# A change to a kernel

A Trainium2 kernel in raw Bass for eight cores. Each change is traced through the code before it is run; then its result is given, and at the end why.

## The inputs

From the reference program:

~~~python
kernel_name = 'mk_lm_tower_d2_tok_ids256_r4_a35104'
~~~

The reference program's inputs, by name, type and shape, before any split over the cores:

~~~text
x: int32 [16, 512]
itok_BS_0_255: int32 [16, 512]
itok_BS_0_511: int32 [16, 512]
itok_BS_0_127: int32 [16, 512]
itok_BS_0_63: int32 [16, 512]
itok_BS_0_3: int32 [16, 512]
L0_tok_E_et: float32 [64, 16]
L0_tok_E_fc: float32 [64, 16]
L0_tok_E_sc: float32 [128, 16]
L0_tok_E_of: float32 [128, 16]
L0_tok_E_tt: float32 [64, 16]
L0_tok_E_rc: float32 [4, 16]
L0_tok_W: float32 [64, 96]
L0_tok_b: float32 [64]
L0_tok_gamma: float32 [64]
L0_tok_beta: float32 [64]
L0_attn_fwd_log_real: float32 [64]
L0_attn_fwd_imag: float32 [64]
L0_attn_fwd_log_Delta: float32 [64]
L0_attn_fwd_B_real: float32 [64, 64]
L0_attn_fwd_B_imag: float32 [64, 64]
L0_attn_fwd_C_real: float32 [64, 64]
L0_attn_fwd_C_imag: float32 [64, 64]
L0_attn_fwd_D: float32 [64]
L0_attn_bwd_log_real: float32 [64]
L0_attn_bwd_imag: float32 [64]
L0_attn_bwd_log_Delta: float32 [64]
L0_attn_bwd_B_real: float32 [64, 64]
L0_attn_bwd_B_imag: float32 [64, 64]
L0_attn_bwd_C_real: float32 [64, 64]
L0_attn_bwd_C_imag: float32 [64, 64]
L0_attn_bwd_D: float32 [64]
L0_ffn_Wq_pk: float32 [64, 512]
L0_ffn_pk_keys: float32 [2, 64, 8, 32]
L0_ffn_Wq: float32 [64, 512]
L0_ffn_keys_table: float32 [32768, 64]
L0_ffn_values_table: float32 [32768, 64]
L0_ffn_Wo: float32 [512, 64]
L1_attn_qkv_w: float32 [64, 192]
L1_attn_qkv_b: float32 [192]
L1_attn_proj_w: float32 [64, 64]
L1_attn_proj_b: float32 [64]
L1_ffn_router_w: float32 [8, 64]
L1_ffn_w1: float32 [8, 64, 64]
L1_ffn_b1: float32 [8, 64]
L1_ffn_w2: float32 [8, 64, 64]
L1_ffn_b2: float32 [8, 64]
~~~

## The kernel

This version passes the check below. Parts that the changes do not touch are left out, as marked.

~~~python
from contextlib import ExitStack
import numpy as np
import concourse.bass as bass
from concourse import mybir
F32 = mybir.dt.float32
F32R = mybir.dt.float32r
F16 = mybir.dt.float16
BF16 = mybir.dt.bfloat16
I32 = mybir.dt.int32
ALU = mybir.AluOpType
ACT = mybir.ActivationFunctionType
AX = mybir.AxisListType
P = 128
CORES = 8
BATCH, S, D = 16, 512, 64
B = BATCH // CORES
TT = S // P
NT = B * TT
# ... lines 19 to 23 left out
EMB = 96
H = 8
DK = 32
NK = 64
JT = NK * NK // P
TOPK = 16
SHIFT = 44.0
CAP = 2 * SHIFT
# ... lines 32 to 38 stand in the diff
TAIL_LOADS = 8
EXPERTS = 8
class Chain:
    def __init__(self, eng, sem, base=0):
        self.eng, self.sem, self.base, self.n = eng, sem, base, 0
    def add(self, ins):
        ins.then_inc(self.sem, 1)
        self.n += 1
        return self.base + self.n
    def after(self, count):
        self.eng.wait_ge(self.sem, count)
    def wait(self):
        self.after(self.base + self.n)
    def link(self, ins):
        self.add(ins)
        self.wait()
def warm_up(nc, k, n, out=7):
    for _ in range(n):
        nc.tensor.matmul(k["bank"][out][:, 0:P], k["ident"][:], k["ident"][:], start=True, stop=True)
def half_table(mem, i):
    tiles, at = slice(i * JT // 2, (i + 1) * JT // 2), slice(splits(i * JT // 2), splits((i + 1) * JT // 2))
    return (mem["table"][:, 0, tiles].rearrange("p (u s) d -> p u s d", s=GROUP)[:, :, 0:SPLIT],
            mem["thigh"][:, 0, at].rearrange("p (u s) d -> p u s d", s=SPLIT),
            mem["tlow"][:, 0, at].rearrange("p (u s) d -> p u s d", s=SPLIT))
def measure(nc, k, ch, g, to):
    norm, V = k["norm"], nc.vector
# ... lines 65 to 71 left out
    at = slice(g * TT, (g + 1) * TT)
    V.tensor_scalar(norm["var"][:, at], norm["mean_var"][:, at, 1], EPS, None, ALU.add).then_inc(norm["measured"], 1)
    ch.link(V.tensor_tensor(to[:, at, :], k["h"][:, at, :], bcast(norm["mean_var"][:, at, 0:1], [P, TT, D]), ALU.subtract))
def deviate(nc, k, act, turn, g):
    norm, at = k["norm"], slice(g * TT, (g + 1) * TT)
    act.wait_ge(norm["measured"], B * turn + g + 1)
    nc.scalar.activation(norm["std"][:, at], norm["var"][:, at], ACT.Sqrt).then_inc(norm["rooted"], 1)
def normalise(nc, k, e, ch, turn, g, to):
    norm, V, at = k["norm"], nc.vector, slice(g * TT, (g + 1) * TT)
    e.wait_ge(norm["rooted"], B * turn + g + 1)
    ch.link(V.reciprocal(norm["scale"][:, at], norm["std"][:, at]))
    return V.tensor_tensor(to[:, at, :], to[:, at, :], bcast(norm["scale"][:, at].unsqueeze(2), [P, TT, D]), ALU.mult)
def bcast(ap, shape):
    return ap.broadcast_to(shape)
def program(nc, io, out):
    with ExitStack() as ctx:
        def sb(name, shape, dt=F32, scope=ctx):
            return scope.enter_context(nc.sbuf_tensor(name, shape, dt))
        bank = [ctx.enter_context(nc.psum_tensor(f"bank{i}", [P, 512], F32)) for i in range(8)]
# ... lines 91 to 119 left out
        with ExitStack() as mem:
            k["mem"] = {
                "xt": sb("k_xt", [P, B * S], F32R, scope=mem),
                "keyhigh": sb("k_keyhigh", [P, H, 2 * NK], F32R, scope=mem),
                "keylow": sb("k_keylow", [P, H, 2 * NK], F32R, scope=mem),
# ... lines 125 to 134 left out
                "loaded": [mem.enter_context(nc.semaphore(f"k_table{i}")) for i in range(2)],
            }
            with ExitStack() as ssm:
                k["ssm"] = {
# ... lines 139 to 144 left out
                    "keyw": sb("keyw", [D, H, 2 * NK], scope=ssm),
# ... lines 146 to 154 left out
def front(nc, io, k):
    bank, ssm, mem, h, ident = k["bank"], k["ssm"], k["mem"], k["h"], k["ident"]
    COL, ROWTAB, INW, EMBED, KEYS = bank[0], bank[1], bank[2], bank[3:3 + B], bank[6:8]
    ANGLES = FINE + S // FINE
    POOL_HOT, ACT_HOT = (0, 1), (2, 3)
    with ExitStack() as c:
        def sb(name, shape, dt=F32):
            return c.enter_context(nc.sbuf_tensor(name, shape, dt))
# ... lines 163 to 193 left out
        keys = sb("keys", [DK, 2 * H, NK])
# ... lines 195 to 198 left out
        ones_ready, sums_ready, mean_ready, tern_ready, rowtab_ready, pieced, hot_pool, hot_act, off_ready, z_ready, z_copied = (
            sem(x) for x in ("ones", "sums", "mean", "tern", "rowtab", "pieced", "hotpool", "hotact", "off", "z", "copied"))
        rates, decays, radius, angles, sines, unit, inverse, coeff, g_ready, inw_ready, inw_copied = (
            sem(x) for x in ("rates", "decays", "radius", "angles", "sines", "unit", "inverse", "coeff", "g", "inw", "inwcopied"))
        merged, copied, masks, dve, pch, thigh, blank = (
            sem(x) for x in ("merged", "keycopied", "masks", "dve", "pch", "thigh", "blank"))
# ... lines 205 to 209 left out
        def fine(f):
            return bcast(trig[:, f, :, 0:FINE].unsqueeze(2), SHAPE)
        def coarse(f):
            return bcast(trig[:, f, :, FINE:].unsqueeze(3), SHAPE)
# ... lines 214 to 218 left out
        def _(sp):
# ... lines 220 to 223 left out
            for chn, parts in VOCAB.items():
                for which, first, n in parts:
                    sp.dma_start(ids[first:first + n, chn], bcast(io[f"id{which}"].unsqueeze(0), [n, B, S])).then_inc(ids_in, 16)
            for dst, src in ((wt[EMB:EMB + 1, :], io["w_bias"]), (tab[:], io["tables_t"])):
                sp.dma_start(dst, src).then_inc(tables_in, 16)
            for dst, src in ((ident[:], io["ident"]), (bx[:], io["ssm_b"]), (cx[:], io["ssm_c"]), (dx[:], io["ssm_d"]),
                             (sgn[:], io["sign_half"]), (ssm["gamma_beta"][:], io["gamma_beta"])):
                sp.dma_start(dst, src).then_inc(ssm_in, 16)
            for dst, src in ((wpk[:], io["wq_pk_t"]), (keys[:], io["pk_keys_t"])):
                sp.dma_start(dst, src).then_inc(keys_in, 16)
            for dst, src in ((mem["sel"][:], io["pair_sel"]), (mem["ident16"][:], io["ident16"]), (ssm["wq"][:], io["wq"]),
                             (mem["wo"][0:D], io["wo"]), (selz32[:], io["tile_sel"]), (causal[:], io["causal"])):
                sp.dma_start(dst, src).then_inc(consts_in, 16)
            tail = k["tail"]
            for dst, src in ((ssm["w2in"], "w2"), (tail["vmask"], "half_rows"), (tail["wqk"], "w_qk"),
                             (tail["wv"], "w_v"), (tail["wp"], "w_p"), (tail["hmask"], "head_rows"),
                             (tail["router"], "router_t"), (tail["w1"], "w1")):
                sp.dma_start(dst[:], io[src]).then_inc(tail["loaded"], 16)
# ... lines 242 to 245 left out
        def _(act):
            A = nc.scalar
            act.wait_ge(rates_in, 16)
            A.activation(v(LR), prm[:, :, 0], ACT.Exp).then_inc(rates, 1)
            A.activation(v(DEL), prm[:, :, 2], ACT.Exp).then_inc(rates, 1)
            act.wait_ge(decays, 2)
            A.activation(v(R), v(AD), ACT.Exp).then_inc(radius, 1)
            A.activation(ssm["decay"][:], v(AD), ACT.Exp).then_inc(radius, 1)
            act.wait_ge(ids_in, 7 * 16)
            for i, chn in enumerate(ACT_HOT):
                n = ROWS[chn]
                A.activation(off[0:n, i], ids[0:n, chn].rearrange("p b t -> p (b t)"), ACT.Abs, bias=rowid[0:n, chn:chn + 1],
                             scale=-1.0).then_inc(off_ready, 1)
                act.wait_ge(off_ready, i + 1)
                A.activation(hot[0:n, chn].rearrange("p b t -> p (b t)"), off[0:n, i], ACT.Relu, bias=1.0, scale=-1.0).then_inc(hot_act, 1)
            act.wait_ge(angles, 1)
            A.activation(trig[:].rearrange("p f d n -> p (f d n)"), ang[:].rearrange("p f d n -> p (f d n)"), ACT.Sin).then_inc(sines, 1)
            for b in range(B):
                act.wait_ge(z_ready, b + 1)
                A.activation(h[:, b * TT:(b + 1) * TT, :], EMBED[b][:, 0:TT * D].rearrange("p (t d) -> p t d", t=TT),
# ... lines 266 to 273 stand in the diff
            raw, high, _ = first_table(0)
            A.activation(high, raw, ACT.Copy).then_inc(thigh, 1)
            act.wait_ge(inw_ready, 1)
            A.activation(ssm["inw"][:], INW[0:D, :].rearrange("p (d j s) -> p d j s", d=2, j=2), ACT.Copy).then_inc(inw_copied, 1)
            for b in range(B):
                deviate(nc, k, act, AFFINE, b)
        @block.tensor
        def _(pe):
# ... lines 282 to 303 left out
            for i in range(2 * H):
                last = T_.matmul(KEYS[i // H][0:D, (i % H) * NK:(i % H + 1) * NK], wpk[:, i, :], keys[:, i, :],
# ... lines 306 to 314 left out
        def _(pool):
            G = nc.gpsimd
            ch = Chain(pool, pch)
            def tt(o, a, b, op):
                return ch.add(G.tensor_tensor(o, a, b, op))
            def ts(o, a, s1, s2, op0, op1=None):
                return ch.add(G.tensor_scalar(o, a, s1, s2, op0, op1) if op1 is not None else G.tensor_scalar(o, a, s1, s2, op0))
            G.memset(ones[:], 1.0).then_inc(ones_ready, 1)
            pool.wait_ge(ids_in, 7 * 16)
            for chn in POOL_HOT:
                n = ROWS[chn]
                G.tensor_scalar(hot[0:n, chn].rearrange("p b t -> p (b t)"), ids[0:n, chn].rearrange("p b t -> p (b t)"),
                                rowid[0:n, chn:chn + 1], None, ALU.is_equal).then_inc(hot_pool, 1)
            pool.wait_ge(consts_in, 6 * 16)
            G.tensor_copy(mem["cmask"][:], causal[:]).then_inc(masks, 1)
            pool.wait_ge(blank, 1)
            G.tensor_copy(mem["selz"][0:3 * TT], selz32[:]).then_inc(masks, 1)
            pool.wait_ge(ssm_in, 6 * 16)
            G.tensor_copy(k["identb"][:], ident[:]).then_inc(masks, 1)
            pool.wait_ge(inverse, 1)
# ... lines 335 to 351 left out
            tt(v(CR), v(T0), v(T1), ALU.subtract)
            tt(v(CI), v(T), v(U), ALU.add)
            ch.wait()
            G.tensor_scalar(v(SCI), v(CI), sgn[:, 0:1], None, ALU.mult).then_inc(coeff, 1)
            G.tensor_scalar(v(SCR), v(CR), sgn[:, 0:1], None, ALU.mult).then_inc(coeff, 1)
            outer2 = ids[:, 0:2].bitcast(F32)
            pool.wait_ge(hot_pool, len(POOL_HOT))
            ch.add(G.tensor_tensor(grid(outer2[:, 0]), coarse(0), fine(1), ALU.mult))
            ch.link(G.tensor_tensor(grid(outer2[:, 1]), coarse(1), fine(0), ALU.mult))
            ch.add(G.tensor_tensor(ssm["sin"][:], outer2[:, 0], outer2[:, 1], ALU.add))
            raw, high, low = first_table(0)
            pool.wait_ge(thigh, 1)
            ch.add(G.tensor_tensor(low, raw, high.bitcast(F32), ALU.subtract))
        @block.vector
        def _(e):
            ch = Chain(e, dve)
# ... lines 368 to 370 left out
            def tt(o, a, b, op):
                ch.link(V.tensor_tensor(o, a, b, op))
            def ts(o, a, s1, s2, op0, op1=None):
                ch.link(V.tensor_scalar(o, a, s1, s2, op0, op1) if op1 is not None else V.tensor_scalar(o, a, s1, s2, op0))
            def stt(o, a, s1, b, op0, op1):
                ch.link(V.scalar_tensor_tensor(o, a, s1, b, op0, op1))
# ... lines 377 to 384 left out
            ch.link(V.reciprocal(colsum[:, 3:4], colsum[:, 2:3]))
# ... lines 386 to 390 left out
            tt(tern[:], tern[:], wt[0:EMB, :], ALU.subtract)
# ... lines 392 to 398 left out
            tt(v(U), v(T), v(BD), ALU.subtract)
            tt(v(BHI), v(T), v(U), ALU.subtract)
            tt(v(BLO), v(BD), v(BHI), ALU.subtract)
            e.wait_ge(multiples_in, 16)
            many = bcast(multiple[:].unsqueeze(1), [P, 2, ANGLES])
# ... lines 404 to 420 left out
            for i, (src, dst) in enumerate(((rowtab[:], left[:, 0]), (left[:, 0], left[:, 1]), (left[:, 1], None))):
                V.tensor_copy(tabp[:, :, i, :], src).then_inc(pieced, 1)
                e.wait_ge(pieced, 2 * i + 1)
                if dst is not None:
                    V.tensor_tensor(dst, src, tabp[:, :, i, :], ALU.subtract).then_inc(pieced, 1)
# ... lines 426 to 430 left out
            V.reciprocal(v(DEN), v(DEN)).then_inc(inverse, 1)
# ... lines 432 to 435 left out
            V.tensor_tensor(trig[:], trig[:], bcast(norm[:].unsqueeze(1), [P, 2, 2, ANGLES]), ALU.mult).then_inc(unit, 1)
# ... lines 437 to 470 left out
def split_biases(nc, rows, b2, left, low, ch):
    G = nc.gpsimd
# ... lines 473 to 478 left out
def ssm_layer(nc, io, k):
    bank, h, ssm = k["bank"], k["h"], k["ssm"]
    with ExitStack() as c:
        def sb(name, shape, dt=F32):
            return c.enter_context(nc.sbuf_tensor(f"s_{name}", shape, dt))
# ... lines 484 to 490 left out
        both = sb("both", [P, 2, S])
# ... lines 492 to 500 left out
        def _(pe):
# ... lines 502 to 505 left out
            def inputs(g, j):
                pe.wait_ge(xs_ready, g + 1)
                for d in (1, 0):
                    for half in range(2):
                        pe.wait_ge(u_used, g * 4 + 2 * (1 - d) + half + 1)
                        nc.tensor.matmul(bank[1 + 2 * d + half][:], ssm["inw"][:, d, half, :], xs[:, j, :],
# ... lines 512 to 544 left out
        def _(act):
            def copy(g, j):
                act.wait_ge(turned_t, g + 1)
                nc.scalar.activation(xs[:, j, :], bank[0][0:D, :], ACT.Copy).then_inc(xs_ready, 1)
# ... lines 549 to 551 left out
            for half in range(2):
                rows = slice(half * D, (half + 1) * D)
                nc.scalar.activation(mem["keyhigh"][rows], ssm["keyw"][:], ACT.Copy).then_inc(highs, 1)
                nc.scalar.activation(mem["wqhigh"][rows], ssm["wq"][:], ACT.Copy).then_inc(highs, 1)
            raw, high, _ = half_table(mem, 1)
            nc.scalar.activation(high, raw, ACT.Copy).then_inc(highs, 1)
# ... lines 558 to 563 left out
        def _(pool):
            ch = Chain(pool, weights)
            tail = k["tail"]
            pool.wait_ge(tail["loaded"], TAIL_LOADS * 16)
            ch.add(nc.gpsimd.tensor_tensor(tail["w2"][:], bcast(ssm["w2in"][:].unsqueeze(2), [P, EXPERTS // 2, 2, D]),
                                           bcast(tail["vmask"][:].unsqueeze(1).unsqueeze(3), [P, EXPERTS // 2, 2, D]), ALU.mult))
            for g in range(B):
# ... lines 571 to 573 left out
                for half, table in enumerate(("cos", "sin")):
                    nc.gpsimd.tensor_tensor(back[:, g, 1, half, :], state[:, g, 1, :], along(table, 1), ALU.mult).then_inc(backed, 1)
            mem = k["mem"]
            raw, high, low = half_table(mem, 1)
            pool.wait_ge(highs, 5)
            for low, raw, high in ((mem["keylow"][0:D], ssm["keyw"][:], mem["keyhigh"][0:D]),
                                   (mem["wqlow"][0:D], ssm["wq"][:], mem["wqhigh"][0:D]), (low, raw, high)):
                ch.add(nc.gpsimd.tensor_tensor(low, raw, high.bitcast(F32), ALU.subtract))
        @block.vector
        def _(e):
            V = nc.vector
            ch = Chain(e, dve)
            e.sem_inc(u_used, 4)
            V.tensor_tensor(pair[:], k["ident"][:, 0:D], k["ident"][:, D:P], ALU.add).then_inc(pair_ready, 1)
            for g in range(B):
                for d in (1, 0):
                    for half, table in enumerate(("cos", "sin")):
                        e.wait_ge(u_ready, 4 * g + 2 * (1 - d) + half + 1)
                        if g and d and half == 0:
                            e.wait_ge(sums, g)
                        V.tensor_tensor(part[:, d, half, :], bank[1 + 2 * d + half][:], along(table, d),
# ... lines 595 to 598 left out
                V.tensor_tensor_scan(state[:, g, 0, :], bcast(ssm["decay"][:, 0:1], [P, S]), turned[:, 0, :], 0.0,
                                     ALU.mult, ALU.add).then_inc(scanned, 1)
                e.wait_ge(sums, g + 1)
                V.tensor_tensor_scan(state[:, g, 1, ::-1], bcast(ssm["decay"][:, 1:2], [P, S]), turned[:, 1, ::-1], 0.0,
                                     ALU.mult, ALU.add).then_inc(scanned, 1)
                e.wait_ge(scanned, 2 * g + 1)
                for half, table in enumerate(("cos", "sin")):
                    V.tensor_tensor(back[:, g, 0, half, :], state[:, g, 0, :], along(table, 0), ALU.mult).then_inc(backed_v, 1)
# ... lines 607 to 614 left out
def candidates():
    runs, at, a = [], 0, 0
    while a < TOPK:
        n = TOPK // (a + 1)
        m = sum(1 for x in range(a, TOPK) if TOPK // (x + 1) == n)
# ... lines 620 to 623 left out
def split(jp):
    return jp % GROUP < SPLIT
def splits(upto):
    return upto // GROUP * SPLIT + min(upto % GROUP, SPLIT)
def memory_turns(nc, io, k, t):
    bank, h, ident = k["bank"], k["h"], k["ident"]
    Z = bank[0:4]
    KV, SC, X, Y = bank[4:8]
    SC16, Y16 = SC[:].bitcast(F16), Y[:].bitcast(BF16)
    RUNS, NCAND = candidates()
    CANDS = len(RUNS) + 1
    N = H * B
    QUADS = JT // 4
    PER_TURN = splits(JT)
# ... lines 638 to 644 stand in the diff
        def sb(name, shape, dt=F32):
            return c.enter_context(nc.sbuf_tensor(f"k_{name}", shape, dt))
        def sem(name):
            return c.enter_context(nc.semaphore(f"k_{name}"))
        table, thigh, tlow, sel, ident16 = t["table"], t["thigh"], t["tlow"], t["sel"], t["ident16"]
        cmask, selz, identb = t["cmask"], t["selz"], k["identb"]
        halves = sb("halves", [P, TT, 5, 2, NK // 2], F16)
        pieces = sb("pieces", [P, 2, 4, S], F16)
        ew = sb("ew", [P, 4, S])
# ... lines 654 to 660 stand in the diff
        cand = sb("cand", [P, TT, NCAND])
# ... lines 662 to 669 stand in the diff
        zleft = sb("zleft", [P, 2, TT])
        zp = sb("zp", [P, 2, P // TT, TT], BF16)
        zr = sb("zr", [P, P], BF16)
        ks = sb("ks", [P, 2, S])
        qs = sb("qs", [P, B, S])
        vp = sb("vp", [P, TT, D])
        pr = sb("pr", [P, 2, S])
        pt = sb("pt", [P, S])
        peak = sb("peak", [P, TT])
# ... lines 679 to 685 stand in the diff
        block = c.enter_context(nc.Block())
        def VP(m):
            return Y if m < N - 1 else X
        def order(m, it):
            return it if m < N - 1 else TT - 1 - it
        def places(m, it):
            if m < N - 1:
                return X, Y, Y, pr[:, it % 2], pt[:]
            return Z[it], (KV, SC)[it % 2], (X, Y)[it % 2], ew[:, it], wt[:, it]
# ... lines 695 to 698 left out
        def high_ready(eng, g):
            n, jp = tile_at(g)
            on_vector = len([x for x in VECTOR_HIGH if x < jp])
            if jp in VECTOR_HIGH:
                eng.wait_ge(s["vhigh"], n * len(VECTOR_HIGH) + on_vector + 1)
            else:
                eng.wait_ge(s["whigh"], n * (PER_TURN - len(VECTOR_HIGH)) + splits(jp) - on_vector + 1)
        def table_split_before(hd, jp):
            return (hd - 1) * QUADS + jp // 4
        def table_parts(hd, q):
            at = slice(splits(4 * q), splits(4 * q + 4))
# ... lines 710 to 712 left out
        def _(sp):
# ... lines 714 to 717 left out
        @block.gpsimd
        def _(pool):
            G = nc.gpsimd
            def combine(n):
                pool.wait_ge(s["ranked"], 2 * TT * (n + 1))
                G.tensor_tensor(under[:], best[:], bcast(best[:, :, :, 0:1], [P, 2, TT, TOPK]), ALU.subtract).then_inc(s["cands"], 1)
                pool.wait_ge(s["cands"], CANDS * n + 1)
                for a, m, cnt, at in RUNS:
# ... lines 726 to 740 stand in the diff
        def _(pe):
            T = nc.tensor
            def scores(n, i):
                x, low, b = i // 2, i % 2, n % B
                if n and i == 0:
                    pe.wait_ge(s["pieces"], 2 * n)
                to, at = SC[:, x * P:(x + 1) * P], slice(b * S + x * P, b * S + (x + 1) * P)
                if low:
                    last = T.matmul(to, t["xt"][:, at], t["keylow"][:, n // B, :], start=False, stop=True)
                else:
                    T.matmul(to, t["xt"][:, at], t["keyhigh"][:, n // B, :], start=True, stop=False)
                if i == 2 * TT - 1:
# ... lines 753 to 759 stand in the diff
                    for x in range(TT):
                        at = bb * S + x * P
                        last = T.transpose(SC16[:, at:at + P], halves[:, x, 2 * r + bb:2 * r + bb + 2].rearrange("p b q k -> p (b q k)"), ident16[:])
                last.then_inc(s["abturned"], 1)
            def pair_scores(g):
                n, jp = tile_at(g)
                if jp % (JT // 2) == 0:
                    pe.wait_ge(s["pieces"], 2 * n + 2 * jp // JT + 1)
# ... lines 768 to 771 left out
            def product(g, part):
# ... lines 773 to 789 left out
                elif part == 1 and split(jp):
                    T.matmul(KV[:], tlow[:, hd % 2, at, :], whigh[:, r, :], start=False, stop=False)
                elif part == 2 and split(jp):
                    pe.wait_ge(s["wlow"], split_before(g) + 1)
                    T.matmul(KV[:], thigh[:, hd % 2, at, :], wlow[:, r, :], start=False, stop=end).then_inc(s["product"], 1)
            def query(n):
# ... lines 796 to 798 left out
                at = slice(b * S, (b + 1) * S)
# ... lines 800 to 802 left out
            def zinv_row(m):
                pe.wait_ge(s["zpieces"], m + 1)
                if m:
                    pe.wait_ge(s["added"], 4 * m)
                T.transpose(Y16[:, 0:P], zp[:, m % 2].rearrange("p a t -> p (a t)"), identb[:]).then_inc(s["zrow"], 1)
# ... lines 808 to 823 left out
            def sim(m, it):
# ... lines 825 to 830 left out
                to = places(m, it)[0]
                if 0 < 4 * m + i and m < N - 1:
                    pe.wait_ge(s["prob"], 4 * m + i)
                if it:
                    T.matmul(to[:, 0:w - P], qs[:, b, it * P:w], ks[:, hd % 2, 0:w - P], start=True, stop=True)
                T.matmul(to[:, w - P:w], qs[:, b, it * P:w], ks[:, hd % 2, w - P:w], start=True, stop=False)
                T.matmul(to[:, w - P:w], identb[:], cmask[:], start=False, stop=True).then_inc(s["sim"], 1)
            def prob_turn(m, it):
                i = order(m, it)
                _, to, _, prob, _ = places(m, it)
# ... lines 841 to 843 left out
                elif it == 0:
# ... lines 845 to 848 left out
                for x in range(it + 1):
                    last = T.transpose(to[:, x * P:(x + 1) * P], prob[:, x * P:(x + 1) * P], ident[:])
                last.then_inc(s["probt"], 1)
            def att_out(m, it, x):
                i = order(m, it)
                _, _, to, _, turned = places(m, it)
# ... lines 855 to 860 left out
                last = T.matmul(to[:, 0:D], turned[:, x * P:(x + 1) * P], vp[:, x, :], start=(x == 0), stop=(x == it))
                if x == it:
                    last.then_inc(s["attout"], 1)
            for b in range(B):
                for x in range(TT):
                    last = T.transpose(Z[b][0:D, x * P:(x + 1) * P], k["normal"][:, b * TT + x, :], ident[:])
                last.then_inc(s["xturned"], 1)
            pe.wait_ge(s["xlow"], 1)
            for i in range(2 * TT):
                scores(0, i)
            warm_up(nc, k, 37)
            pe.wait_ge(s["xlow"], B)
# ... lines 873 to 876 left out
            for i in range(2 * TT):
                scores(1, i)
            for n in range(N):
                m, ahead = n - 1, n + 1 < N
                for jp in range(JT):
# ... lines 882 to 897 left out
                    for i in range(4):
                        if SCORES_AT <= jp < SCORES_AT + 2 and n + 2 < N:
                            scores(n + 2, 4 * (jp - SCORES_AT) + i)
# ... lines 901 to 924 left out
                    for x in range(it + 2):
                        att_out(N - 1, it + 1, x)
            att_out(N - 1, 0, 0)
            warm_up(nc, k, 8, out=4)
        @block.scalar
        def _(act):
            A = nc.scalar
# ... lines 932 to 939 stand in the diff
            def high(n):
# ... lines 941 to 948 stand in the diff
            def exps(g):
                act.wait_ge(s["zready"], g + 1)
                if g >= 4:
                    act.wait_ge(s["weight"], g - 3)
                A.activation(ew[:, g % 4, :], Z[g % 4][:], ACT.Exp).then_inc(s["exp"], 1)
            def high_weights(g):
                act.wait_ge(s["weight"], g + 1)
                A.activation(whigh[:, g % RING, :], wt[:, g % RING, :], ACT.Copy).then_inc(s["whigh"], 1)
            def copy_query(n):
                act.wait_ge(s["qready"], n // B // 2 * B + n % B + 1)
                A.activation(qs[:, n % B, :], X[:], ACT.Copy, scale=D ** -0.5).then_inc(s["qcopy"], 1)
            def copy_kv(m):
# ... lines 961 to 963 left out
                A.activation(kvs[:], KV[:], ACT.Copy).then_inc(s["kvcopy"], 1)
            def zr_copy(m):
                act.wait_ge(s["zrow"], m + 1)
                A.activation(zr[:], Y16[:, 0:P], ACT.Copy).then_inc(s["zrcopy"], 1)
            def att_exp(m, it):
# ... lines 969 to 971 left out
                sims, _, _, prob, _ = places(m, it)
                if 4 * m + i > 1 and m < N - 1:
                    act.wait_ge(s["probt"], 4 * m + max(i - 1, 0))
                A.activation(prob[:, 0:w], sims[:, 0:w], ACT.Exp, bias=peak[:, it:it + 1],
                             accum_out=rsum[:, it:it + 1]).then_inc(s["prob"], 1)
            def att_copy(m, it):
# ... lines 978 to 980 left out
                _, probt, _, _, turned = places(m, it)
                if 4 * m + i and m < N - 1:
                    act.wait_ge(s["attout"], 4 * m + i)
                A.activation(turned[:, 0:w], probt[:, 0:w], ACT.Copy).then_inc(s["ptcopy"], 1)
            for b in range(B):
                act.wait_ge(s["xturned"], b + 1)
                A.activation(t["xt"][0:D, b * S:(b + 1) * S], Z[b][0:D, :], ACT.Copy).then_inc(s["xhigh"], 1)
# ... lines 988 to 995 left out
            for n in range(N):
                m, ahead = n - 1, n + 1 < N
                for jp in range(JT):
# ... lines 999 to 1022 left out
                    if split(jp) and jp not in VECTOR_HIGH:
# ... lines 1024 to 1034 left out
        def _(e):
            V = nc.vector
            ch = Chain(e, s["dve"])
            def table_high(hd, q):
                raw, high, _ = table_parts(hd, q)
# ... lines 1040 to 1044 left out
            def table_low(hd, q):
                raw, high, low = table_parts(hd, q)
                e.wait_ge(s["thigh"], (hd - 1) * QUADS + q + 1)
                V.tensor_tensor(low, raw, high.bitcast(F32), ALU.subtract).then_inc(s["tlow"], 1)
            done = {}
            def rank_top(n, x):
                if x == 0:
                    e.wait_ge(s["sscopy"], n + 1)
# ... lines 1053 to 1063 stand in the diff
                    V.max(best[:, a, x, 8:16], rest[:, x, a, :]).then_inc(s["ranked"], 1)
            def select_top(n, x):
                if x == 0:
                    e.wait_ge(s["cands"], CANDS * (n + 1))
                    if n:
                        e.wait_ge(s["tops"], n)
                done["ftop", x] = ch.add(V.max(final[:, x, 0:8], cand[:, x, :]))
            def select_drop(n, x):
                ch.after(done["ftop", x])
# ... lines 1073 to 1135 stand in the diff
                    e.wait_ge(s["product"], g - RING + 1)
                V.scalar_tensor_tensor(wt[:, g % RING, :], Z[g % 4][:], -SHIFT, ew[:, g % 4, :], ALU.is_ge,
                                       ALU.mult).then_inc(s["weight"], 1)
            def high_weights(g):
                e.wait_ge(s["weight"], g + 1)
                V.tensor_copy(whigh[:, g % RING, :], wt[:, g % RING, :]).then_inc(s["vhigh"], 1)
            def scale_keys(m):
                e.wait_ge(s["kvcopy"], m + 1)
                e.wait_ge(s["zbcast"], m + 1)
                rows = slice(m // B % 2 * D, (m // B % 2 + 1) * D)
                V.tensor_tensor(ks[rows, m // B % 2, :], Y[rows, :], kvs[D:P, :], ALU.mult).then_inc(s["kready"], 1)
            def scale_values(m):
                e.wait_ge(s["vproj"], m + 1)
                V.tensor_tensor(vp[:], VP(m)[:, 0:TT * D].rearrange("p (t d) -> p t d", t=TT),
                                bcast(zi[:, m % 2, :].unsqueeze(2), [P, TT, D]), ALU.mult).then_inc(s["vready"], 1)
# ... lines 1151 to 1155 left out
            def att_add(m, it):
                i = order(m, it)
                e.wait_ge(s["prob"], 4 * m + i + 1)
                ch.add(V.reciprocal(rinv[:, it:it + 1], rsum[:, it:it + 1]))
                e.wait_ge(s["attout"], 4 * m + i + 1)
                ch.wait()
                at = h[:, m % B * TT + it, :]
                V.scalar_tensor_tensor(at, places(m, it)[2][:, 0:D], rinv[:, it:it + 1], at, ALU.mult, ALU.add).then_inc(s["added"], 1)
# ... lines 1164 to 1175 stand in the diff
            for b in range(B):
                at = slice(b * S, (b + 1) * S)
                e.wait_ge(s["xhigh"], b + 1)
                V.tensor_tensor(t["xt"][D:P, at], Z[b][0:D, :], t["xt"][0:D, at].bitcast(F32), ALU.subtract).then_inc(s["xlow"], 1)
            for at in sorted(STEPS):
                for step, i in STEPS[at]:
                    step(0, i)
            weights(0)
            for n in range(N):
                m, ahead = n - 1, n + 1 < N
                for jp in range(JT):
# ... lines 1187 to 1196 left out
                    if ahead:
                        for step, i in STEPS.get(jp, ()):
# ... lines 1199 to 1207 left out
                    if jp in VECTOR_HIGH:
# ... lines 1209 to 1220 left out
def window_attention(nc, io, k):
    bank, h, ident = k["bank"], k["h"], k["ident"]
# ... lines 1223 to 1225 left out
    with ExitStack() as c:
        def sb(name, shape, dt=F32):
            return c.enter_context(nc.sbuf_tensor(f"w_{name}", shape, dt))
# ... lines 1229 to 1242 left out
        low = sb("low", [P, 2, H, W])
# ... lines 1244 to 1247 left out
        ones, turned, xs_ready, qk_ready, q_ready, k_ready, kblk_ready, v_ready, vblk_ready, scored, \
            lowered, exped, pturned, pt_ready, o_ready, o_scaled, oturned, ot_ready, projected, added, dve = (
                sem(x) for x in ("ones", "turned", "xs", "qk", "q", "k", "kblk", "v", "vblk", "scored",
                                 "lowered", "exped", "pturned", "pt", "o", "oscaled", "oturned", "ot", "proj", "added",
# ... lines 1252 to 1256 left out
        def _(sp):
            sp.dma_start(b2[:], io["b2"]).then_inc(b2_in, 16)
        @block.tensor
        def _(pe):
# ... lines 1261 to 1280 left out
            def scores(g, j, x):
# ... lines 1282 to 1284 left out
                pe.wait_ge(lowered, 4 * g + x + 1)
                last = T.matmul((S0, S1)[x % 2][:], q[:, j, x, :], kblk[:, j, x].rearrange("p h t -> p (h t)"), start=True, stop=True)
                last.then_inc(scored, 1)
            def turn_probs(g, x):
                pe.wait_ge(exped, 4 * g + x + 3)
                pe.wait_ge(pt_ready, 4 * g + x + 1)
                for pair in range(H // 2):
                    s = slice(pair * P, (pair + 1) * P)
# ... lines 1293 to 1358 left out
        def _(act):
            A = nc.scalar
            def copy_in(g):
                act.wait_ge(turned, g + 1)
                A.activation(xs2[0:D, g], bcast(XT[0:D, :].rearrange("p (w t) -> p w t", w=NW).unsqueeze(2), [D, NW, 2, W]),
                             ACT.Copy).then_inc(xs_ready, 1)
            def copy_qk(g, j):
# ... lines 1366 to 1370 left out
                for a in range(2):
                    A.activation(kk[a * D:(a + 1) * D], v[D:P, :, a, :], ACT.Copy).then_inc(k_ready, 1)
# ... lines 1373 to 1375 left out
            def exp(g, x):
                act.wait_ge(lowered, 4 * g + x + 3)
                A.activation(ex[:, x % 2, :], low[:, x % 2].rearrange("p h t -> p (h t)"), ACT.Exp).then_inc(exped, 1)
            def copy_probs(g, x):
                act.wait_ge(pturned, 4 * g + x + 1)
                A.activation(pt[:, x % 2, :], (PT0, PT1)[x % 2][:], ACT.Copy).then_inc(pt_ready, 1)
            def copy_out(g):
# ... lines 1383 to 1385 left out
                A.activation(raw[:], OUT[g % 2][:], ACT.Copy).then_inc(raw_ready, 1)
            def copy_turned(g):
# ... lines 1388 to 1390 left out
                A.activation(ot[0:D, :], TAIL[0:D, :], ACT.Copy).then_inc(ot_ready, 1)
# ... lines 1392 to 1413 left out
        def _(pool):
            G = nc.gpsimd
            def key_blocks(g, j):
                pool.wait_ge(k_ready, 2 * g + 2)
                for x in range(TT):
                    G.tensor_tensor(kblk[:, j, x], bcast(kk[:, x].unsqueeze(1), [P, H, W]),
                                    bcast(hmask[:].unsqueeze(2), [P, H, W]), ALU.mult).then_inc(kblk_ready, 1)
            for g in range(B):
                G.memset(xs2[D:D + 1, g], 1.0).then_inc(ones, 1)
                pool.wait_ge(ones, g + 1)
            G.memset(q[:], 0.0).then_inc(zeroed, 1)
            pool.wait_ge(zeroed, 1)
            G.memset(ot[D:D + 1, :], 1.0).then_inc(ones, 1)
# ... lines 1427 to 1430 left out
            G.memset(k["tail"]["one"][:], 1.0).then_inc(ones, 1)
            pool.wait_ge(ones, B + 2)
            G.memset(k["tail"]["b2rows"][:], 0.0).then_inc(ones, 1)
# ... lines 1434 to 1436 left out
        def _(e):
            V = nc.vector
            ch = Chain(e, dve)
            def lower(g, x):
# ... lines 1441 to 1444 left out
                V.tensor_tensor(low[:, x % 2], s, bcast(mx[:, x % 2, :].unsqueeze(2), [P, H, W]), ALU.subtract).then_inc(lowered, 1)
            def value_blocks(g, j):
                e.wait_ge(v_ready, g + 1)
                V.tensor_tensor(vblk[:, j, :, :, 0:HD], VAL[g][:].rearrange("p (n a d) -> p n a d", a=2, d=HD),
                                bcast(vmask[:].unsqueeze(1).unsqueeze(3), [P, NW * H // 2, 2, HD]), ALU.mult).then_inc(vblk_ready, 1)
            def scale(g):
# ... lines 1451 to 1455 left out
                V.tensor_tensor(o[:].rearrange("p x (h d) -> p x h d", h=H), out[:, :, :, 0:HD],
                                bcast(rs[:].unsqueeze(3), [P, TT, H, HD]), ALU.mult).then_inc(o_scaled, 1)
            def add(g):
                at = slice(g * TT, (g + 1) * TT)
                e.wait_ge(projected, g + 1)
                V.tensor_tensor(h[:, at, :], h[:, at, :], TAIL[:, 0:TT * D].rearrange("p (x d) -> p x d", x=TT),
                                ALU.add).then_inc(added, 1)
            e.sem_inc(lowered, 2)
# ... lines 1464 to 1487 left out
def experts(nc, k, out):
    bank, h, ident = k["bank"], k["h"], k["ident"]
    XT, LG, HID, OUT = bank[0:2], bank[2], bank[3:5], bank[5:7]
    E, PAIRS = EXPERTS, EXPERTS // 2
    with ExitStack() as c:
        def sb(name, shape, dt=F32):
            return c.enter_context(nc.sbuf_tensor(f"e_{name}", shape, dt))
# ... lines 1495 to 1500 left out
        low = sb("low", [P, NT, E])
# ... lines 1502 to 1504 left out
        top = sb("top", [P, NT, 8])
        rest = sb("rest", [P, NT, E])
# ... lines 1507 to 1510 left out
        stored, ones, turned, xs_ready, routed, lowered, exped, hid_ready, gelued, out_ready, out_used, \
            summed, added, dve, skipped = (
                sem(x) for x in ("stored", "ones", "turned", "xs", "routed", "lowered", "exped", "hid",
# ... lines 1514 to 1518 left out
        def _(sp):
            to = out.rearrange("(t p) d -> p t d", p=P)
            for g in range(B):
                sp.wait_ge(added, g + 1)
                sp.dma_start(to[:, rows(g), :], h[:, rows(g), :]).then_inc(stored, 16)
            sp.wait_ge(stored, 16 * B)
        @block.tensor
        def _(pe):
# ... lines 1527 to 1569 left out
        def _(act):
            A = nc.scalar
            for g in range(B):
                act.wait_ge(turned, g + 1)
                A.activation(xs[0:D, g, :], XT[g][0:D, :], ACT.Copy).then_inc(xs_ready, 1)
            act.wait_ge(lowered, 1)
            A.activation(ex[:], low[:], ACT.Exp).then_inc(exped, 1)
            for i in range(B * PAIRS):
                act.wait_ge(hid_ready, i + 1)
                A.activation(hid[:, i // PAIRS, i % PAIRS, :], HID[i % 2][:], ACT.Gelu).then_inc(gelued, 1)
        @block.gpsimd
        def _(pool):
            G = nc.gpsimd
            G.memset(xs[D:D + 1], 1.0).then_inc(ones, 1)
            pool.wait_ge(ones, 1)
            G.tensor_tensor(h[:], h[:], k["normal"][:], ALU.add).then_inc(skipped, 1)
        @block.vector
        def _(e):
            V = nc.vector
            ch = Chain(e, dve)
            def choose():
                scores = LG[:, 0:NT * E].rearrange("p (x e) -> p x e", x=NT)
                e.wait_ge(routed, B)
                ch.link(V.tensor_reduce(mx[:], scores, AX.X, ALU.max))
                V.tensor_tensor(low[:], scores, bcast(mx[:].unsqueeze(2), [P, NT, E]), ALU.subtract).then_inc(lowered, 1)
# ... lines 1595 to 1610 left out
            def weigh(x):
# ... lines 1612 to 1614 left out
                V.tensor_tensor(weighed[:, x % 2], OUT[x % 2][:].rearrange("p (e d) -> p e d", e=E),
                                bcast(comb[:, x, :].unsqueeze(2), [P, E, D]), ALU.mult).then_inc(out_used, 1)
# ... lines 1617 to 1649 left out
    ssm = [{n: f[f"L0_attn_{d}_{n}"] for n in ("log_real", "imag", "log_Delta", "B_real", "B_imag", "C_real", "C_imag", "D")}
           for d in ("fwd", "bwd")]
# ... lines 1652 to 1703 left out
~~~

## The check

Each version is built for the chip and then run in the instruction-level simulator with its race detector on. The run must end, and the outputs must be finite and agree with the reference within bounds. A version can fail by a data race, a semaphore race, a deadlock, NaN or inf, wrong values, a read of memory that it has not written, or a refusal by the build. The simulator fills memory that was never written with NaN and refuses most reads of bytes that still belong to an earlier tile.

## Change 1, to the kernel above

~~~diff
--- before.py
+++ after.py
@@ -32,7 +32,7 @@
 AHEAD = 3
 LAG = 4
 RING = 6
-GROUP, SPLIT = 8, 7
+GROUP, SPLIT = 4, 3
 W = 64
 HD = D // H
 FINE = 32
@@ -266,8 +266,8 @@
                              ACT.Copy).then_inc(z_copied, 1)
             act.wait_ge(merged, 1)
             for half in range(2):
-                A.activation(ssm["keyw"][:, :, half * NK:(half + 1) * NK],
-                             KEYS[half][0:D, :].rearrange("p (h n) -> p h n", h=H), ACT.Copy).then_inc(copied, 1)
+                A.activation(ssm["keyw"][:].rearrange("p h (b a n) -> p h b a n", b=2, a=2)[:, :, :, half, :],
+                             KEYS[half][0:D, :].rearrange("p (h b n) -> p h b n", h=H, b=2), ACT.Copy).then_inc(copied, 1)
             for b in range(B):
                 deviate(nc, k, act, EMBEDDING, b)
             act.wait_ge(mem["loaded"][0], 16)
@@ -638,7 +638,7 @@
     PARTS = QUADS // B
     PART_AT = ((11, 13), (19, 25), (26, 27), (29, 30))
     SCORES_AT = 28
-    VECTOR_HIGH = (17, 25, 29)
+    VECTOR_HIGH = ()
     ATT = [dict(sim=9 + 4 * it, peak=10 + 4 * it, exp=12 + 4 * it, turn=13 + 4 * it, copy=14 + 4 * it, out=15 + 4 * it,
                 add=16 + 4 * it) for it in range(TT)]
     with ExitStack() as c:
@@ -654,7 +654,7 @@
         wt = sb("w", [P, RING, S])
         whigh = sb("whigh", [P, RING, S], F32R)
         wlow = sb("wlow", [P, RING, S], F32R)
-        ss = sb("ss", [P, TT, 2, NK])
+        ss = sb("ss", [P, TT, 2, 2, NK // 2])
         rest = sb("rest", [P, TT, 2, NK])
         best = sb("best", [P, 2, TT, TOPK])
         under = sb("under", [P, 2, TT, TOPK])
@@ -662,8 +662,8 @@
         crest = sb("crest", [P, TT, NCAND])
         final = sb("final", [P, TT, TOPK])
         junk = sb("junk", [P, 2, TT, TOPK])
-        sm = sb("sm", [P, 2, TT])
-        ab = sb("ab", [P, TT, 5, NK // 2])
+        sm = sb("sm", [P, TT])
+        shift = sb("shift", [P, TT, 2, 2])
         zsum = sb("zsum", [P, TT])
         zi = sb("zi", [P, 2, TT])
         kvs = sb("kvs", [P, S])
@@ -679,7 +679,7 @@
         rsum = sb("rsum", [P, TT])
         rinv = sb("rinv", [P, TT])
         s = {x: sem(x) for x in (
-            "xturned", "xhigh", "xlow", "zpieces", "scores", "sscopy", "ranked", "cands", "offsets",
+            "xturned", "xhigh", "xlow", "zpieces", "zinv", "finals", "pool", "scores", "sscopy", "ranked", "cands", "offsets",
             "tops", "zexp", "abready", "abturned", "hi", "lo", "pieces", "zready", "exp", "weight", "whigh", "vhigh", "wlow", "thigh",
             "tlow", "product", "kvcopy", "qready", "qcopy", "zrow", "zrcopy", "zbcast", "kready", "vproj", "vready",
             "sim", "peaked", "prob", "probt", "ptcopy", "attout", "added", "dve")}
@@ -726,15 +726,42 @@
                     o = cand[:, :, at:at + m * cnt].rearrange("p t (m c) -> p t m c", m=m)
                     G.tensor_tensor(o, bcast(under[:, 0, :, a:a + m].unsqueeze(3), [P, TT, m, cnt]),
                                     bcast(under[:, 1, :, 0:cnt].unsqueeze(2), [P, TT, m, cnt]), ALU.add).then_inc(s["cands"], 1)
+            pch = Chain(pool, s["pool"])
+            def offsets(n):
+                pool.wait_ge(s["finals"], TT * (n + 1))
+                pch.link(G.tensor_scalar(sm[:], final[:, :, TOPK - 1], -(1.0 + 2.0 ** -20), 2.0 ** -16, ALU.mult, ALU.add))
+                if n:
+                    pool.wait_ge(s["abready"], n)
+                    pool.wait_ge(s["zexp"], n)
+                G.tensor_scalar(shift[:, :, :, 1], bcast(sm[:].unsqueeze(2), [P, TT, 2]), CAP, -SHIFT, ALU.min, ALU.add).then_inc(s["offsets"], 1)
+                pool.wait_ge(s["offsets"], n + 1)
+                G.tensor_tensor(junk[:, 0], final[:], bcast(shift[:, :, 0, 1:2], [P, TT, TOPK]), ALU.add).then_inc(s["tops"], 1)
+            def inverse_pieces(n):
+                j = n % 2
+                pool.wait_ge(s["zinv"], n + 1)
+                if n >= 2:
+                    pool.wait_ge(s["zrow"], n - 1)
+                pch.link(G.tensor_copy(zp[:, j, 0], zi[:, j, :]))
+                pch.link(G.tensor_tensor(zleft[:, 0], zi[:, j, :], zp[:, j, 0], ALU.subtract))
+                pch.link(G.tensor_copy(zp[:, j, 1], zleft[:, 0]))
+                pch.link(G.tensor_tensor(zleft[:, 1], zleft[:, 0], zp[:, j, 1], ALU.subtract))
+                G.tensor_copy(zp[:, j, 2], zleft[:, 1]).then_inc(s["zpieces"], 1)
             def low_weights(g):
                 high_ready(pool, g)
                 r = g % RING
                 G.tensor_tensor(wlow[:, r, :], wt[:, r, :], whigh[:, r, :].bitcast(F32), ALU.subtract).then_inc(s["wlow"], 1)
             combine(0)
+            offsets(0)
+            inverse_pieces(0)
             for n in range(N):
                 for jp in range(JT):
-                    if jp == 9 and n + 1 < N:
-                        combine(n + 1)
+                    if n + 1 < N:
+                        if jp == 9:
+                            combine(n + 1)
+                        if jp == 19:
+                            offsets(n + 1)
+                        if jp == 27:
+                            inverse_pieces(n + 1)
                     if split(jp):
                         low_weights(n * JT + jp)
         @block.tensor
@@ -753,7 +780,7 @@
                     last.then_inc(s["scores"], 1)
             def turn_pieces(n, r):
                 if r == 0:
-                    pe.wait_ge(s["lo"], n + 1)
+                    pe.wait_ge(s["lo"], 2 * n + 2)
                 else:
                     pe.wait_ge(s["pieces"], 2 * n + 1)
                 for bb in range(2):
@@ -932,8 +959,8 @@
             def copy_scores(n):
                 act.wait_ge(s["scores"], n + 1)
                 if n:
-                    act.wait_ge(s["abready"], n)
-                A.activation(ss[:].rearrange("p t a k -> p (t a k)"), SC[:], ACT.Copy).then_inc(s["sscopy"], 1)
+                    act.wait_ge(s["ranked"], 2 * TT * n)
+                A.activation(ss[:].rearrange("p t b a k -> p (t b a k)"), SC[:], ACT.Copy).then_inc(s["sscopy"], 1)
             def sums(n):
                 act.wait_ge(s["tops"], n + 1)
                 A.activation(junk[:, 1], junk[:, 0], ACT.Exp).then_inc(s["zexp"], 1)
@@ -941,8 +968,9 @@
                 act.wait_ge(s["abready"], n + 1)
                 if n:
                     act.wait_ge(s["abturned"], 2 * n)
-                A.activation(halves[:].rearrange("p t b q k -> p (t b) q k")[:, :, 0, :],
-                             ab[:].rearrange("p t b k -> p (t b) k"), ACT.Copy).then_inc(s["hi"], 1)
+                src = SC[:].rearrange("p (t b k) -> p t b k", t=TT, b=4)
+                A.activation(halves[:, :, 0:4, 0, :], src, ACT.Copy).then_inc(s["hi"], 1)
+                A.activation(halves[:, :, 4, 0, :], src[:, :, 0, :], ACT.Copy).then_inc(s["hi"], 1)
             def copy_pieces(n, r):
                 act.wait_ge(s["abturned"], 2 * n + r + 1)
                 A.activation(pieces[:, n % 2, 2 * r:2 * r + 2, :].rearrange("p b t -> p (b t)"), SC16, ACT.Copy).then_inc(s["pieces"], 1)
@@ -1053,11 +1081,11 @@
                     if n:
                         e.wait_ge(s["cands"], CANDS * n)
                 for a in range(2):
-                    done["top", x] = ch.add(V.max(best[:, a, x, 0:8], ss[:, x, a, :]))
+                    done["top", x] = ch.add(V.max(best[:, a, x, 0:8], ss[:, x, :, a, :]))
             def rank_drop(n, x):
                 ch.after(done["top", x])
                 for a in range(2):
-                    done["drop", x] = ch.add(V.match_replace(rest[:, x, a, :], best[:, a, x, 0:8], ss[:, x, a, :], -3e38))
+                    done["drop", x] = ch.add(V.match_replace(rest[:, x, a, :].rearrange("p (b k) -> p b k", b=2), best[:, a, x, 0:8], ss[:, x, :, a, :], -3e38))
             def rank_next(n, x):
                 ch.after(done["drop", x])
                 for a in range(2):
@@ -1073,63 +1101,30 @@
                 done["fdrop", x] = ch.add(V.match_replace(crest[:, x, :], final[:, x, 0:8], cand[:, x, :], -3e38))
             def select_next(n, x):
                 ch.after(done["fdrop", x])
-                done["final"] = ch.add(V.max(final[:, x, 8:16], crest[:, x, :]))
-            def offset(n, _):
-                ch.after(done["final"])
-                done["sm"] = ch.add(V.tensor_scalar(sm[:, 0, :], final[:, :, TOPK - 1], -(1.0 + 2.0 ** -20), 2.0 ** -16,
-                                                    ALU.mult, ALU.add))
-            def offset_cap(n, _):
-                ch.after(done["sm"])
-                V.tensor_scalar(sm[:, 1, :], sm[:, 0, :], CAP, -SHIFT, ALU.min, ALU.add).then_inc(s["offsets"], 1)
-            def shift_tops(n, _):
-                e.wait_ge(s["offsets"], n + 1)
-                V.tensor_tensor(junk[:, 0], final[:], bcast(sm[:, 1, :].unsqueeze(2), [P, TT, TOPK]),
-                                ALU.add).then_inc(s["tops"], 1)
+                V.max(final[:, x, 8:16], crest[:, x, :]).then_inc(s["finals"], 1)
             def sum_tops(n, _):
                 e.wait_ge(s["zexp"], n + 1)
                 done["zsum"] = ch.add(V.tensor_reduce(zsum[:], junk[:, 1], AX.X, ALU.add))
-            def lowered(n, i):
-                k2 = NK // 2
-                if i == 0:
+            def lowered(n, a):
+                if a == 0:
                     e.wait_ge(s["ranked"], 2 * TT * (n + 1))
-                    if n:
-                        e.wait_ge(s["hi"], n)
-                a, out, src = ((0, ab[:, :, 0:3:2, :], ss[:, :, 0, :]), (0, ab[:, :, 4:5, :], ss[:, :, 0, 0:k2]),
-                               (1, ab[:, :, 1:4:2, :], ss[:, :, 1, :]))[i]
-                m = out.shape[2]
-                done["ab"] = ch.add(V.tensor_tensor(out, src.rearrange("p t (b k) -> p t b k", b=m),
-                                                    bcast(best[:, a, :, 0:1].unsqueeze(3), [P, TT, m, k2]), ALU.subtract))
-            def shifted(n, _):
+                to = SC[:].rearrange("p (t b a k) -> p t b a k", t=TT, b=2, a=2)[:, :, :, a, :]
+                done["ab"] = ch.add(V.tensor_tensor(to, to, bcast(best[:, a, :, 0:1].unsqueeze(3), [P, TT, 2, NK // 2]), ALU.subtract))
+            def bounded(n, _):
                 ch.after(done["ab"])
                 e.wait_ge(s["offsets"], n + 1)
-                done["ab"] = ch.add(V.tensor_tensor(ab[:, :, 1:4:2, :], ab[:, :, 1:4:2, :],
-                                                    bcast(sm[:, 1, :].unsqueeze(2).unsqueeze(3), [P, TT, 2, NK // 2]), ALU.add))
-            def bounded(n, _):
-                ch.after(done["ab"])
-                V.tensor_scalar(ab[:], ab[:], -30000.0, None, ALU.max).then_inc(s["abready"], 1)
-            def zinv(n, i):
-                j = n % 2
-                if i == 0:
-                    ch.after(done["zsum"])
-                else:
-                    ch.after(done["z"])
-                if i == 0:
-                    done["z"] = ch.add(V.reciprocal(zi[:, j, :], zsum[:]))
-                elif i == 1:
-                    done["z"] = ch.add(V.tensor_copy(zp[:, j, 0], zi[:, j, :]))
-                elif i == 2:
-                    done["z"] = ch.add(V.tensor_tensor(zleft[:, 0], zi[:, j, :], zp[:, j, 0], ALU.subtract))
-                elif i == 3:
-                    done["z"] = ch.add(V.tensor_copy(zp[:, j, 1], zleft[:, 0]))
-                elif i == 4:
-                    done["z"] = ch.add(V.tensor_tensor(zleft[:, 1], zleft[:, 0], zp[:, j, 1], ALU.subtract))
-                else:
-                    V.tensor_copy(zp[:, j, 2], zleft[:, 1]).then_inc(s["zpieces"], 1)
-            def low(n, _):
-                e.wait_ge(s["hi"], n + 1)
-                v = halves[:].rearrange("p t b q k -> p (t b) q k")
-                V.tensor_tensor(v[:, :, 1, :], ab[:].rearrange("p t b k -> p (t b) k"), v[:, :, 0, :],
-                                ALU.subtract).then_inc(s["lo"], 1)
+                to = SC[:].rearrange("p (n k) -> p n k", k=NK // 2)
+                V.scalar_tensor_tensor(to, to, -30000.0,
+                                       bcast(shift[:].rearrange("p t b a -> p (t b a)").unsqueeze(2), [P, 4 * TT, NK // 2]),
+                                       ALU.max, ALU.add).then_inc(s["abready"], 1)
+            def low(n, i):
+                e.wait_ge(s["hi"], 2 * n + 2)
+                at, src = ((slice(0, 4), slice(0, 4)), (slice(4, 5), slice(0, 1)))[i]
+                V.tensor_tensor(halves[:, :, at, 1, :], SC[:].rearrange("p (t b k) -> p t b k", t=TT, b=4)[:, :, src, :],
+                                halves[:, :, at, 0, :], ALU.subtract).then_inc(s["lo"], 1)
+            def inverse(n, _):
+                ch.after(done["zsum"])
+                V.reciprocal(zi[:, n % 2, :], zsum[:]).then_inc(s["zinv"], 1)
             def weights(g):
                 e.wait_ge(s["exp"], g + 1)
                 if g >= RING:
@@ -1164,12 +1159,12 @@
             STEPS = {0: [(rank_top, 0), (rank_top, 1)], 1: [(rank_top, 2)], 2: [(rank_top, 3), (rank_drop, 0)],
                      3: [(rank_drop, 1)], 4: [(rank_drop, 2), (rank_next, 0)], 5: [(rank_drop, 3)],
                      6: [(rank_next, 1), (rank_next, 2)], 7: [(rank_next, 3)],
-                     8: [(lowered, 0)], 9: [(lowered, 1)], 10: [(lowered, 2)],
+                     9: [(lowered, 0)], 10: [(lowered, 1)],
                      12: [(select_top, 0), (select_top, 1)], 13: [(select_top, 2), (select_top, 3)],
                      14: [(select_drop, 0), (select_drop, 1)], 15: [(select_drop, 2), (select_drop, 3)],
                      16: [(select_next, 0), (select_next, 1)], 17: [(select_next, 2), (select_next, 3)],
-                     18: [(offset, 0)], 19: [(offset_cap, 0)], 20: [(shift_tops, 0), (shifted, 0)], 21: [(bounded, 0)], 23: [(low, 0)], 24: [(sum_tops, 0)]}
-            STEPS |= {25 + i: [(zinv, i)] for i in range(6)}
+                     21: [(bounded, 0)], 23: [(low, 0), (low, 1)], 24: [(sum_tops, 0)], 25: [(inverse, 0)]}
+            ch.link(V.memset(shift[:], 0.0))
             for half in range(2):
                 ch.add(V.memset(ks[half * D:(half + 1) * D, 1 - half, :], 0.0))
             ch.link(V.memset(zp[:, :, 3:, :], 0.0))
~~~

### Trace

1. The hunks, in order.
 - `GROUP, SPLIT` goes from 8, 7 to 4, 3.
 - `keyw` columns go from (half, n) to (b, a, n).
 - `VECTOR_HIGH` becomes empty.
 - `ss` becomes [P, TT, 2, 2, 32] in order t, b, a, k.
 - `sm` shrinks, `ab` goes, and `shift` [P, TT, 2, 2] arrives.
 - Semaphores `zinv`, `finals` and `pool` are added.
 - Pool gains `offsets` and `inverse_pieces`.
 - PE waits `lo` at 2n+2.
 - Scalar `copy_scores` waits `ranked`, and `high` reads SC (bank 5) in two copies.
 - Vector `rank_top` and `rank_drop` take 3-D views. `lowered` and `bounded` work in place in SC. `low` has two parts, and `inverse` is one reciprocal.
 - `STEPS` is reshaped, and `shift` gets a memset.

2. Split counts. JT = 64*64/128 = 32. `splits(32)` = 8*3 = 24, and `splits(16)` = 12. `half_table` views 16 tiles as 4 groups of 4 cut to 3, against 12 = 4*3, so the shapes match. `table_parts` takes `splits(4q)` to `splits(4q+4)`, always three slots, matching tiles 4q to 4q+2. The raw side and the allocation are left out. The high and low tables shrink if sized by `splits`, and `ab` frees 2560 bytes per partition, against 64 for `shift`, so no space sum is needed.

3. `high_ready` with an empty tuple. `on_vector` is 0, so the wait is `n * 24 + splits(jp) + 1` on `whigh`. Scalar makes one for every tile where `split(jp) and jp not in VECTOR_HIGH`: jp 0, 1, 2, 4, ... At jp 30, splits = 23, so the wait is 24n+24, the last of the turn. The counts agree. Unsplit tiles get no `whigh`; their product lines are left out.

4. Key layout. `KEYS[half]` as (h, b, n) goes into `[:, :, :, half, :]` of (b, a, n). Both are [64, 8, 2, 32]. A 128-column row of scores is then b0a0, b0a1, b1a0, b1a1. Old `ab` held index 0 and 2 = a0, 1 and 3 = a1, 4 = a0b0. New `halves` indices 0:4 take SC in (b, a) order and index 4 takes `src[:, :, 0, :]`, the same five blocks. For ranking, `ss[:, x, :, a, :]` walks b then k, the original key order; `rest` rearranged is [P, 2, 32] like its source. The Trainium skill does not say that `max` or `match_replace` refuses a second free dim.

5. Does SC stay intact from the score matmuls to `low`? For n: PE `scores(n)`, Scalar `sscopy`, then `rank_top` waits `sscopy` n+1, and `lowered` waits `ranked` 8(n+1). So the Vector write into bank 5 follows the Scalar read. PE next writes SC in `turn_pieces(n, 0)`, after `lo` 2n+2, which is both reads of `low`. `scores(n+1)` waits `pieces` 2(n+1), which is both copies of SC16. With n = 0: lo 2, pieces 2, then `scores(1)`. With n = 5: lo 12, pieces 12. Attention for m < N-1 lives in X and Y by `places`; only the last m takes SC, after all pieces. No printed line puts another PE write in the gap.

6. Can two engines meet in bank 5? PSUM must be guarded by bank, reads included, as the Trainium skill's PSUM page states. Scalar `high` starts after `abready` n+1, which `bounded` raises on completion. Vector `low` waits `hi` 2n+2, so both Scalar copies are over. `copy_pieces` waits `abturned`. Every handover of the bank carries a wait.

7. `ss` reuse. Old guard `abready` existed since `lowered` read `ss`. Now its readers are `rank_top` and `rank_drop`; `rank_next` comes after `done["drop", x]` and makes 2 per x, 8 per n. `copy_scores(n)` waits `2 * TT * n`: for n = 1, 8, all of head 0. Closed.

8. Operands. `lowered` and `bounded` take one PSUM input each (SC) with `best` or `shift` from SBUF, and write fp32. In `bounded`, the view (n k) has n = (t b a), matching flattened `shift`; a = 0 gets 0 from the memset, a = 1 the offset. The max now precedes the add, giving at lowest about -30044, inside fp16. Pool touches `sm`, `final`, `shift`, `junk`, `zi`, `zp`, `zleft`, all SBUF.

9. `shift` first writes. The Vector memset is linked before the steps; Pool `offsets(0)` waits `finals` 4, raised by Vector later, so it follows the memset. Overwrite at n waits `abready` n, after `bounded(n-1)`. `junk[:, 0]` waits `zexp` n. `sm` is linked before reading, and its reader is awaited by `offsets` n+1. `junk[:, 0]` reads a finished `shift`.

10. Removed chain entry: `select_next` no longer feeds `ch`. Does `select_drop(n+1)` overwrite `crest` still being read? `select_top(n+1)` first waits `tops` n+1, which Pool raises after `finals` 4(n+1). This covers `final` as well.

11. `zi`, `zsum` and `junk[:, 1]`. `inverse(n+1)` writes the slot of n-1, still read by Pool. Vector's `scale_keys(n-1)` waits `zbcast` n, behind `zrow` and `zpieces` n; its call is left out but must precede `sim` at jp 9, and `inverse` is at 25. `zsum`: `sum_tops(n+1)` waits `zexp`, behind `tops` from Pool, which has already passed `zinv` n+1 in `inverse_pieces(n)`. The same path protects `junk[:, 1]`, since `inverse` waits for the reduction.

12. `zp[:, j]` reuse waits `zrow` n-1, the transpose of m = n-2. The first four piece operations are linked. The last copy reads `zleft[:, 1]` without a link, and the next write comes a turn later on the same engine. Is that open? Each Q7 core serves its own partitions in order. Between them lie `wlow` increments that PE `product` awaits, and `product` gates Vector `weight`, Scalar `whigh` and then Pool's `high_ready`. Closed.

13. Could Pool block the pipeline? At jp 19 Pool waits `finals` from Vector jp 17, having done `low_weights(18)`. Vector there needs `product` at least RING behind its weights, about jp 12, with `wlow` long made. `bounded` at 21 needs Pool at 19, which needs `whigh(18)`. Scalar's `sums` must sit about jp 20 to 24, past that copy. At jp 27 Pool waits `zinv` from Vector 25, needing `product` about 20. In the prologue `offsets(0)` follows four `finals`, and `bounded(0)` is independent of `zexp`. No cycle appears; the exact Scalar and PE slots are left out.

14. Weighing. No fault was met. The riskiest new access is the in-place Vector work on bank 5, closed by `pe.wait_ge(s["lo"], 2 * n + 2)` and `act.wait_ge(s["abready"], n + 1)`. Remaining doubt lies in the 3-D `max` operands and the unseen schedule lines. The forecast is that it passes.

Verdict before the run: it passes the check (chance of passing: 80 in 100).

### Result

The version passed the check. It also gave the right result on a Trainium2 chip.

## Why change 1 passed

A near version failed with a data race:

~~~text
PsumBankConflict: PSUM bank conflict (core 0): DVE READ(bank5) and the earlier Activation READ(bank5) both use PSUM bank 5, partitions 0-31, and nothing orders them: the earlier instruction is Activation instruction #36 and engine DVE is only synchronized with Activation instructions through #35.
Prior Instruction I-7107 : ACT Activation out=[dt.float16@k_halves_set+256:[[1280, 128], [320, 4], [1, 32]]] in=[dt.float32@bank5_set:[[512, 128], [128, 4], [1, 32]], 0, 1, 0] func=ActivationFunctionType.Copy  update:S[k_hi]++1
[cut]
~~~

From that version to this one:

~~~diff
--- before.py
+++ after.py
@@ -1119,5 +1119,5 @@
                                        ALU.max, ALU.add).then_inc(s["abready"], 1)
             def low(n, i):
-                e.wait_ge(s["hi"], 2 * n + i + 1)
+                e.wait_ge(s["hi"], 2 * n + 2)
                 at, src = ((slice(0, 4), slice(0, 4)), (slice(4, 5), slice(0, 1)))[i]
                 V.tensor_tensor(halves[:, :, at, 1, :], SC[:].rearrange("p (t b k) -> p t b k", t=TT, b=4)[:, :, src, :],
~~~

The change moves the subtraction and capping out of `ab` in SBUF and into `SC`, which is bank5. Scalar now reads that bank in two copies, each raising `s["hi"]`, and Vector reads it again in `low`. The PSUM page states that two engines may not touch one bank and quadrant at once, reads included, so this handover needs a full wait.

The line that gives it is `e.wait_ge(s["hi"], 2 * n + 2)`. For n = 0 it asks for 2, which only the completion of both copies reaches. `bounded` raises `abready` before Scalar starts, and PE waits `s["lo"]` at `2 * n + 2` before it overwrites the bank.

The near version waited `2 * n + i + 1`. With i = 0 that is 1, met by the first copy. The message fits: Activation instruction #36 writes `k_halves_set+256` from bank5, which is the second copy, into `halves[:, :, 4, 0, :]`, and DVE was ordered only through #35. The bytes `low` needed for its own part were ready; nothing ordered the second copy's read of the bank before the read in `low`. The passing run shows the full wait removes the report, and the chip result was right.

The trace in hindsight. The forecast was right. Step 6 decided it: `low` waits `hi` 2n+2, "so both Scalar copies are over". Its counts hold: two increments per turn from `high`, two from `low`, and a PE wait of 2n+2. No step's conclusion is false, but step 7 names its range wrongly: `ranked` at 8 covers turn 0 only, and with B = 2 head 0 holds turns 0 and 1. The guard needs only turn 0 there, so its conclusion stands. Step 4 left open whether `max` and `match_replace` take a second free dimension; the build and both passes settle that for these shapes. Step 11 rested on a left-out `scale_keys` call, and step 13 on unseen Scalar and PE slots; the run showed no race or deadlock there. Step 2 left the allocation of the tables unseen, and the build accepted it.

To carry over. When a buffer shared by two engines moves from SBUF to PSUM, check that each wait covers every earlier access of the other engine to the whole bank, reads included, and not only the part whose data the next instruction needs.
